# A change to a kernel

A Trainium2 kernel in raw Bass. Each change is traced through the code before it is run; then its result is given, and at the end why.

## The inputs

The reference program's inputs, by name, type and shape:

~~~text
L0_attn_x: float32 [1, 8192, 512]
L0_attn_wq: float32 [512, 512]
L0_attn_bq: float32 [512]
L0_attn_wk: float32 [512, 512]
L0_attn_bk: float32 [512]
L0_attn_wv: float32 [512, 512]
L0_attn_bv: float32 [512]
L0_attn_wbeta: float32 [512, 16]
L0_attn_bbeta: float32 [16]
L0_attn_wo: float32 [512, 512]
L0_attn_bo: float32 [512]
L0_attn_w1: float32 [512, 2048]
L0_attn_b1: float32 [2048]
L0_attn_w2: float32 [2048, 512]
L0_attn_b2: float32 [512]
L0_attn_ln1_scale: float32 [512]
L0_attn_ln2_scale: float32 [512]
L0_ffn_Win: float32 [512, 64]
L0_ffn_bin_: float32 [64]
L0_ffn_W1: float32 [64, 16]
L0_ffn_b1: float32 [64, 16]
L0_ffn_W2: float32 [64, 16]
L0_ffn_b2: float32 [64]
L0_ffn_Wout: float32 [64, 512]
L0_ffn_bout: float32 [512]
~~~

## The kernel

This version passes the check below. Parts that the changes do not touch are left out, as marked.

~~~python
import itertools
from contextlib import ExitStack
import concourse.bass as bass
import concourse.mybir as mybir
import numpy as np
F32 = mybir.dt.float32
F32R = mybir.dt.float32r
ALU = mybir.AluOpType
ACT = mybir.ActivationFunctionType
AX = mybir.AxisListType
P = 128
D = 512
NF = D // P
HEADS, HD = 16, 32
GROUPS = HEADS // 4
DFF = 2048
NM = DFF // P
TOK = 512
NB = TOK // P
SUP = 1024
CH = 32
NC = SUP // CH
NU = GROUPS * NC
TC = TOK // CH
TU = GROUPS * TC
P1, V1, K1, Q1, KT1 = range(5)
B2, P2, V2, K2, Q2 = range(5)
WIDE = 3 * CH
LN_EPS, RMS_EPS, NORM_EPS = 1e-5, 1e-6, 1e-6
SHORT = {"allow_slow_non_contiguous": True}
C_ID, C_GM, C_BD, C_EYE, C_POW, C_END = 0, 128, 192, 196, 228, 244
# ... lines 32 to 44 left out
class Lane:
    def __init__(self, sem):
        self.sem, self.count, self.work, self.waited = sem, 0, [], {}
    def do(self, issue, *waits):
        self.wait(*waits)
        self.count += 1
        self.work.append(("do", issue, None))
        return self.sem, self.count
    def wait(self, *waits):
        for w in waits:
            if w is None:
                continue
            if isinstance(w, list):
                self.wait(*w)
                continue
            sem, value = w
            if self.waited.get(id(sem), 0) < value:
                self.waited[id(sem)] = value
                self.work.append(("wait", sem, value))
    def dma(self, box, out, src, *waits, **kw):
        self.wait(*waits)
        box.count += 16
        self.work.append(("dma", (out, src, kw), box.sem))
        return box.sem, box.count
    def run(self, eng):
        for kind, what, arg in self.work:
            if kind == "wait":
                eng.wait_ge(what, arg)
            elif kind == "do":
                what(eng).then_inc(self.sem, 1)
            else:
                out, src, kw = what
                eng.dma_start(out, src, **kw).then_inc(arg, 16)
class Box:
    def __init__(self, sem):
        self.sem, self.count = sem, 0
def macaron(nc, a, consts, out, x1_d, z_d, heads_d, beta_d, lt_d):
    T = a["L0_attn_x"].shape[1]
    NT, NS = T // TOK, T // SUP
# ... lines 84 to 88 left out
    with top:
        def sem(name):
            return top.enter_context(nc.semaphore(name))
        def box(name):
            return Box(sem(name))
        pe, act, dve, pool, sp = (Lane(sem(f"s_{n}")) for n in ("pe", "act", "dve", "pool", "sp"))
        lanes = (pe, act, dve, pool, sp)
        def sbuf(stack, name, shape, dt=F32):
            return stack.enter_context(nc.sbuf_tensor(name, shape, dt))
        bank = [top.enter_context(nc.psum_tensor(f"bank{i}", [P, 512], F32)) for i in range(8)]
# ... lines 99 to 132 left out
        ready = [par, half_w, half_b, fold]
        def layernorm(buf, stats, mv, rs, nm, got, freed):
            for b in range(NB):
                t = dve.do(lambda e, b=b: e.bn_stats(stats[:, b, :], buf[:, b, :]), got)
                if b % 2:
                    yield
            def ag(e):
                for b in range(NB):
                    r = e.bn_aggr(mv[:, b, :], stats[:, b, :])
                return r
# ... lines 143 to 146 left out
            return dve.do(lambda e: e.scalar_tensor_tensor(nm[:, :], mv[:, :, 0], -1.0, rs[:, :],
                                                           ALU.mult, ALU.mult), t_rs)
        def apply_norm(dst, src, rs, nm, got, freed):
            return [act.do(lambda e, b=b: e.activation(dst[:, b, :], src[:, b, :], ACT.Identity,
                                                       bias=nm[:, b:b + 1], scale=rs[:, b:b + 1]),
                           got, freed) for b in range(NB)]
        def apply_norm_block(dst, src, rs, nm, b, got, freed):
            return act.do(lambda e: e.activation(dst[:, b, :], src[:, b, :], ACT.Identity, bias=nm[:, b:b + 1],
                                                 scale=rs[:, b:b + 1]), got, freed)
        def turn(src, f, bk, got):
            def go(e):
                for b in range(NB):
                    r = e.transpose(bank[bk][:, b * P:(b + 1) * P], src[:, b, f * P:(f + 1) * P], ident)
                return r
            return pe.do(go, got, par, bank_read[bk])
        def hidden(xT, got, bk, relu, g, g_free, R, key):
            def mm(e):
                for f in range(NF):
                    r = e.matmul(bank[bk][:, :], win[:, f, :], xT[:, f, :], start=f == 0, stop=f == NF - 1)
                return r
            R["win", key] = s = pe.do(mm, got, ready, bank_read[bk])
            acc = g_free
            for h in range(8):
# ... lines 170 to 176 left out
                else:
                    acc = dve.do(lambda e, h=h, rb=rb: e.scalar_tensor_tensor(
                        g[:, :], rb["t"][:, :], w2t[:, h:h + 1], g[:, :], ALU.mult, ALU.add), t, acc)
                rb["read"] = acc
                bank_read[bk] = t
                R["g", key] = acc
                if h % 2:
                    yield
        def ffn_out(g, got, buf, base, banks):
            done = []
            for b in range(NB):
                bk = banks[b % len(banks)]
                m = pe.do(lambda e, b=b, bk=bk: e.matmul(bank[bk][:, :], g[:, b * P:(b + 1) * P], wout[:, :],
                                                         start=True, stop=True), got, bank_read[bk])
                t = dve.do(lambda e, b=b, bk=bk: e.tensor_tensor(buf[:, b, :], bank[bk][:, :], buf[:, b, :],
                                                                 ALU.add), m, base)
                bank_read[bk] = t
                done.append(t)
            return done, m
        def add_row(buf, rowt, got):
            return [pool.do(lambda e, b=b: e.tensor_tensor(buf[:, b, :], buf[:, b, :], rowt[:, :], ALU.add),
                            got) for b in range(NB)]
        def load_split(pieces, stage, d_stage):
            last = []
            free = [None, None]
            for i, (src, hi, lo) in enumerate(pieces):
                s = stage[i % 2]
                n = hi.shape[-1]
                t = sp.dma(d_stage[i % 2], s[:, 0:n], src, free[i % 2])
                th = act.do(lambda e, s=s, hi=hi, n=n: e.activation(hi, s[:, 0:n], ACT.Copy), t)
                tl = dve.do(lambda e, s=s, hi=hi, lo=lo, n=n: e.tensor_tensor(lo, s[:, 0:n], hi, ALU.subtract),
                            th)
                free[i % 2] = tl
                last = [th, tl]
            return last
        def product(e, o, lhs, rhs, first, last):
            e.matmul(o, lhs[0], rhs[0], start=first, stop=False)
            e.matmul(o, lhs[0], rhs[1], start=False, stop=False)
            return e.matmul(o, lhs[1], rhs[0], start=False, stop=last)
        def flat(v):
            return v.rearrange("p u j -> p (u j)")
        def bd_build(lane, dst, src, n, *waits):
            return lane.do(lambda e: e.tensor_tensor(
                dst, src.unsqueeze(2).broadcast_to([P, n, 4, CH]),
                bdmask.unsqueeze(1).unsqueeze(3).broadcast_to([P, n, 4, CH]), ALU.mult), *waits)
        def bd_build_act(lane, dst, src, n, *waits):
            def go(e):
                for h in range(4):
                    r = e.activation(dst[:, :, h, :], src, ACT.Copy, scale=bdmask[:, h:h + 1])
                return r
            return lane.do(go, *waits)
        def barrier():
            now = [(ln.sem, ln.count) for ln in (pe, act, dve, pool) if ln.count]
            for ln in lanes:
                ln.wait(now)
        kinds = ("k", "q", "v")
        def projections():
            with ExitStack() as st:
                wp = {}
                hb = sbuf(st, "hb", [P, 5, TU, CH])
                rawk = sbuf(st, "rawk", [P, TU, CH])
                kbuf = sbuf(st, "kbuf", [P, TU, CH])
                kt = hb[:, KT1, :, :]
                ltb = sbuf(st, "ltb", [P, TU, CH])
                bs = sbuf(st, "bs", [P, TC, CH])
                bg = sbuf(st, "bg", [P, TC, GROUPS])
                nrm = sbuf(st, "nrm", [P, TU])
                rn = sbuf(st, "rn", [P, TU])
                bdk = [sbuf(st, f"bdk{i}", [P, 4, 4, CH]) for i in range(2)]
                stage = [flat(b[:, 0:TC, :]) for b in (kbuf, ltb)]
                d_stage = [box(f"d_stage{i}") for i in range(2)]
                pieces = []
                for n in kinds:
                    w = sbuf(st, f"w{n}_hi", [P, NF, D], F32R), sbuf(st, f"w{n}_lo", [P, NF, D], F32R)
                    wp[n] = w
                    pieces += [(a[f"L0_attn_w{n}"][k * P:(k + 1) * P, :], w[0][:, k, :], w[1][:, k, :])
                               for k in range(NF)]
                wbeta = rawk[:, 0:TC, :].rearrange("p (k x) c -> p k (x c)", k=NF)
                wb = sbuf(st, "wb_hi", [P, NF, P], F32R), sbuf(st, "wb_lo", [P, NF, P], F32R)
                bias = {n: sbuf(st, f"b{n}", [P, GROUPS]) for n in kinds}
                bbeta = sbuf(st, "bbeta", [P, 1])
                ln1 = sbuf(st, "ln1", [P, NF])
                d_w = box("d_w")
                z1 = pool.do(lambda e: e.memset(wbeta, 0.0))
                z2 = pool.do(lambda e: e.memset(bbeta[:, :], 0.0))
                wbraw = sbuf(st, "wbraw", [P, NF, HEADS])
                tw = sp.dma(d_w, wbraw[:, :, :], a["L0_attn_wbeta"].rearrange("(k p) h -> p k h", p=P), z2)
                for h in range(4):
                    tw = sp.dma(d_w, bbeta[32 * h:32 * h + GROUPS, :],
                                a["L0_attn_bbeta"].rearrange("(g h o) -> h g o", h=4, o=1)[h], **SHORT)
                for n in kinds:
                    tw = sp.dma(d_w, bias[n][:, :], a[f"L0_attn_b{n}"].rearrange("(g p) -> p g", p=P), **SHORT)
                tw = sp.dma(d_w, ln1[:, :], a["L0_attn_ln1_scale"].rearrange("(g p) -> p g", p=P), **SHORT)
                for h in range(4):
                    z1 = dve.do(lambda e, h=h: e.tensor_copy(wbeta[:, :, 32 * h:32 * h + GROUPS],
                                                             wbraw[:, :, h:HEADS:4]), tw, z1)
                t = act.do(lambda e: e.activation(wb[0][:, :, :], wbeta, ACT.Copy), z1)
                t2 = dve.do(lambda e: e.tensor_tensor(wb[1][:, :, :], wbeta, wb[0][:, :, :], ALU.subtract), t)
                w_ready = load_split(pieces, stage, d_stage) + [t, t2, tw]
                X = [sbuf(st, f"X{i}", [P, NB, D]) for i in range(2)]
                Y = [sbuf(st, f"Y{i}", [P, NB, D]) for i in range(2)]
                xT = sbuf(st, "xT", [P, NF, TOK])
                hT = sbuf(st, "hT_hi", [P, NF, TOK], F32R), sbuf(st, "hT_lo", [P, NF, TOK], F32R)
                relu = [dict(t=sbuf(st, f"relu{i}", [P, TOK]), read=None) for i in range(2)]
                g = [sbuf(st, f"g{i}", [P, TOK]) for i in range(2)]
                stats = [sbuf(st, f"stats{i}", [P, NB, 6]) for i in range(2)]
                mv = [sbuf(st, f"mv{i}", [P, NB, 2]) for i in range(2)]
                rs = [sbuf(st, f"rs{i}", [P, NB]) for i in range(2)]
                nm = [sbuf(st, f"nm{i}", [P, NB]) for i in range(2)]
                ri = sbuf(st, "ri", [P, NB])
                proj = [sbuf(st, f"proj{i}", [P, TOK]) for i in range(2)]
                d_x = [box(f"d_x{i}") for i in range(2)]
                d_x1 = [box(f"d_x1{i}") for i in range(2)]
                d_beta, d_lt = box("d_beta"), box("d_lt")
                d_hb = [box(f"d_hb{i}") for i in range(4)]
                T1 = {}
                x1_stored = [None, None]
                proj_read = [None, None]
                stored = {}
                def front(t):
                    i = t % 2
                    got = sp.dma(d_x[i], X[i][:, :, :], x_v[t], x1_stored[i])
                    yield
                    tn = yield from layernorm(X[i], stats[0], mv[0], rs[0], nm[0], got, T1.get(("xn", t - 1)))
                    xn, xb = [], []
                    for b in range(NB):
                        xn += [apply_norm_block(Y[i], X[i], rs[0], nm[0], b, tn, T1.get(("hturn", t - 2)))]
                        xb += [dve.do(lambda e, b=b: e.tensor_tensor(X[i][:, b, :], X[i][:, b, :], boutb[:, :],
                                                                     ALU.add), xn[-1], half_b)]
                        T1["xn", t], T1["xb", t] = xn, xb
                        yield
                turn_banks = itertools.cycle((3, 4, 5))
                def turn_x(t, f):
                    i, bk = t % 2, next(turn_banks)
                    T1["xturn", t] = m = turn(Y[i], f, bk, T1["xn", t])
                    T1["xT", t] = bank_read[bk] = act.do(
                        lambda e: e.activation(xT[:, f, :], bank[bk][:, :], ACT.Copy), m, T1.get(("win", t - 1)))
                def s2(t):
                    return hidden(xT, T1["xT", t], next(turn_banks), relu, g[t % 2], T1.get(("wout", t - 2)), T1, t)
                def s3(t):
                    i = t % 2
                    x1, m = ffn_out(g[i], T1["g", t], X[i], T1["xb", t], (6, 7))
                    T1["wout", t] = m
                    yield
                    x1_stored[i] = sp.dma(d_x1[i], x1_v[t], X[i][:, :, :], x1)
                    tn = yield from layernorm(X[i], stats[1], mv[1], rs[1], nm[1], x1, T1.get(("h", t - 1)))
                    q = dve.do(lambda e: e.tensor_tensor(ri[:, :], rs[1][:, :], rs[1][:, :], ALU.mult), tn,
                               T1.get(("h", t - 1)))
                    q = dve.do(lambda e: e.tensor_tensor(ri[:, :], ri[:, :], mv[1][:, :, 1], ALU.mult), q)
                    q = dve.do(lambda e: e.tensor_scalar(ri[:, :], ri[:, :], RMS_EPS, None, ALU.add), q)
                    q = pool.do(lambda e: e.tensor_tensor(ri[:, :], ri[:, :], neg_half, ALU.pow), q)
                    yield
                    h, y = [], []
                    for b in range(NB):
                        y.append(apply_norm_block(Y[i], X[i], rs[1], nm[1], b, tn, T1["xturn", t]))
                        h.append(dve.do(lambda e, b=b: e.tensor_scalar(Y[i][:, b, :], Y[i][:, b, :], ri[:, b:b + 1],
                                                                       None, ALU.mult), y, q))
                        if b % 2:
                            yield
                    T1["h", t] = h
                    x1_stored[i] = [x1_stored[i], y]
                def turn_h(t, f):
                    hi, lo = hT
                    bk, free = next(turn_banks), T1.get(("proj", t - 1))
                    T1["hturn", t] = m = turn(Y[t % 2], f, bk, T1["h", t])
                    th = act.do(lambda e: e.activation(hi[:, f, :], bank[bk][:, :], ACT.Copy,
                                                       scale=ln1[:, f:f + 1]), m, free, tw)
                    T1["hT", t, f] = bank_read[bk] = dve.do(lambda e: e.scalar_tensor_tensor(
                        lo[:, f, :], bank[bk][:, :], ln1[:, f:f + 1], hi[:, f, :], ALU.mult, ALU.subtract),
                        m, th, free)
                def units(g4):
                    return slice(g4 * TC, (g4 + 1) * TC)
                turns = iter(range(1 << 30))
                def product_of(t, kind, g4=0):
                    n = next(turns)
                    bk, slot = n % 3, n % 2
                    w = wb if kind == "b" else wp[kind]
                    c = slice(g4 * P, (g4 + 1) * P)
                    for f in range(NF):
                        m = pe.do(lambda e, f=f: product(e, bank[bk][:, :], (w[0][:, f, c], w[1][:, f, c]),
                                                         (hT[0][:, f, :], hT[1][:, f, :]), f == 0, f == NF - 1),
                                  T1["hT", t, f], w_ready, bank_read[bk] if f == 0 else None)
                    T1["proj", t] = m
                    u = units(g4)
                    dst, free = {"b": (proj[slot][:, :], proj_read[slot]),
                                 "v": (proj[slot][:, :], proj_read[slot]),
                                 "k": (flat(rawk[:, u, :]), T1.get(("bd", t - 1, g4))),
                                 "q": (flat(hb[:, Q1, u, :]), [stored.get("q"), T1.get(("gram", t - 1, g4))])}[kind]
                    ev = act.do(lambda e: e.activation(
                        dst, bank[bk][:, :], ACT.Sigmoid if kind == "b" else ACT.Identity,
                        bias=bbeta[:, 0:1] if kind == "b" else bias[kind][:, g4:g4 + 1]), m, free)
                    bank_read[bk] = ev
                    if kind == "b":
                        q = dve.do(lambda e: e.transpose(bs[:, :, :].rearrange("p c g -> p (c g)"), proj[slot][:, :]),
                                   ev, T1.get(("kb", t - 1)), T1.get("bg"))
                        proj_read[slot] = q
                        T1["bs", t] = q
                        q = pool.do(lambda e: e.tensor_copy(bg[:, :, :], bs[:, :, 0:GROUPS]), q, stored.get("b"))
                        T1["bg"] = q
                        stored["b"] = sp.dma(d_beta, beta_d[t], bg[:, :, :], q)
                    elif kind == "v":
                        proj_read[slot] = dve.do(lambda e: e.transpose(flat(hb[:, V1, u, :]), proj[slot][:, :]),
                                                 ev, stored.get("v"))
                        T1["v", t] = proj_read[slot]
                    else:
                        T1[kind, t, g4] = ev
                def prepare(t, g4):
                    u = units(g4)
                    K = hb[:, K1, u, :]
                    q = dve.do(lambda e: e.transpose(flat(K), flat(rawk[:, u, :])), T1["k", t, g4], stored.get("k"),
                               T1.get(("gram", t - 1, g4)))
                    sq = act.do(lambda e: e.activation(kbuf[:, u, :], K, ACT.Square), q,
                                T1.get(("kbT", t - 1, g4)), w_ready)
                    yield
                    q = dve.do(lambda e: e.tensor_reduce(nrm[:, u], kbuf[:, u, :], AX.X, ALU.add), sq)
                    q = pool.do(lambda e: e.tensor_tensor(nrm[:, u], nrm[:, u], pos_half.broadcast_to([P, TC]),
                                                          ALU.pow), q)
                    yield
                    q = dve.do(lambda e: e.tensor_scalar(nrm[:, u], nrm[:, u], NORM_EPS, None, ALU.add), q)
                    q = dve.do(lambda e: e.reciprocal(rn[:, u], nrm[:, u]), q)
                    kn = dve.do(lambda e: e.tensor_tensor(K, K, rn[:, u].unsqueeze(2).broadcast_to([P, TC, HD]),
                                                          ALU.mult), q)
                    T1["kb", t] = kb = pool.do(lambda e: e.tensor_tensor(
                        kbuf[:, u, :], K, bs[:, :, g4:g4 + 1].broadcast_to([P, TC, HD]), ALU.mult), kn, T1["bs", t])
                    T1["kT", t, g4] = dve.do(lambda e: e.transpose(flat(hb[:, KT1, u, :]), flat(K)), kn)
                    T1["kn", t] = kn
                    yield
                    T1["kbT", t, g4] = dve.do(lambda e: e.transpose(flat(rawk[:, u, :]), flat(kbuf[:, u, :])), kb)
                    if g4 == GROUPS - 1:
                        stored["k"] = sp.dma(d_hb[2], heads_d[t, :, K1, :, :], hb[:, K1, :, :], T1["kn", t])
                    yield
                def spread(t, u):
                    k = (u // 4) % 2
                    build = bd_build if k else bd_build_act
                    T1["bd", t, u // TC] = T1["bdk", k] = build(
                        pool if k else act, bdk[k][:, :, :, :], rawk[:, u:u + 4, :], 4, T1["kbT", t, u // TC], T1.get(("bdu", k)))
                def gram(t, u):
                    k, g4 = (u // 4) % 2, u // TC
                    bk = 6 + k
                    def mm(e):
                        for n in range(4):
                            r = e.matmul(bank[bk][:, n * WIDE:(n + 1) * WIDE].rearrange("p (s i) -> p s i", s=3),
                                         bdk[k][:, n, :, :].rearrange("p h j -> p (h j)"),
                                         hb[:, K1:KT1 + 1, u + n, :], start=True, stop=True)
                        return r
                    m = pe.do(mm, T1["bdk", k], T1["kT", t, g4], T1["q", t, g4], bank_read[bk])
                    T1["bdu", k] = m
                    gb = bank[bk][:, 0:4 * WIDE].rearrange("p (u s i) -> p u s i", s=3, i=CH)
                    t1 = dve.do(lambda e: e.tensor_tensor(
                        ltb[:, u:u + 4, :], gb[:, :, 2, :], gmask[:, 0:1, :].broadcast_to([P, 4, CH]), ALU.mult),
                        m, stored.get("lt"))
                    t2 = dve.do(lambda e: e.tensor_tensor(
                        hb[:, P1, u:u + 4, :], gb[:, :, 1, :], gmask[:, 1:2, :].broadcast_to([P, 4, CH]),
                        ALU.mult), m, stored.get("pv"))
                    bank_read[bk] = [t1, t2]
                    T1["gram", t, g4] = m
                    if u == TU - 4:
                        stored["lt"] = sp.dma(d_lt, lt_d[t // 2, :, :, (t % 2) * TC:(t % 2 + 1) * TC, :],
                                              ltb[:, :, :].rearrange("p (g c) i -> p g c i", g=GROUPS), t1)
                        stored["pv"] = sp.dma(d_hb[0], heads_d[t, :, P1, :, :], hb[:, P1, :, :], t2)
                def finish(*chains):
                    for c in chains:
                        for _ in c:
                            pass
                for t in (0, 1):
                    finish(front(t))
                    for f in range(NF):
                        turn_x(t, f)
                    if t == 0:
                        finish(s2(0), s3(0))
                        for f in range(NF):
                            turn_h(0, f)
                relus = s2(1)
                for t in range(NT):
                    chains, all_chains = [], []
                    def start(chain):
                        chains.append(chain)
                        all_chains.append(chain)
                    def tick():
                        for c in list(chains):
                            if next(c, 0) == 0:
                                chains.remove(c)
                    if t + 1 < NT:
                        start(relus)
                    product_of(t, "b")
                    tick()
                    for g4 in range(GROUPS):
                        product_of(t, "k", g4)
                        tick()
                        start(prepare(t, g4))
                        if g4 == 1 and t + 1 < NT:
                            start(s3(t + 1))
                        product_of(t, "v", g4)
                        if g4 == 2 and t + 2 < NT:
                            start(front(t + 2))
                        tick()
                    stored["v"] = sp.dma(d_hb[3], heads_d[t, :, V1, :, :], hb[:, V1, :, :], T1["v", t])
                    spread(t, 0)
                    spread(t, 4)
                    for g4 in range(GROUPS):
                        product_of(t, "q", g4)
                        tick()
                        for u in range(g4 * TC, (g4 + 1) * TC, 4):
                            if g4 < GROUPS - 1:
                                gram(t, u)
                                spread(t, u + 8)
                    stored["q"] = sp.dma(d_hb[1], heads_d[t, :, Q1, :, :], hb[:, Q1, :, :], T1["q", t, GROUPS - 1])
                    finish(*all_chains)
                    last = [("g", TU - TC + 4 * n) for n in range(4)]
                    for what, n in (("h", 0), last[0], ("h", 1), last[1], ("x", 0), ("h", 2), last[2], ("x", 1),
                                    ("h", 3), last[3], ("x", 2), ("x", 3)):
                        if what == "g":
                            gram(t, n)
                            if n + 8 < TU:
                                spread(t, n + 8)
                        elif what == "h" and t + 1 < NT:
                            turn_h(t + 1, n)
                        elif what == "x" and t + 2 < NT:
                            turn_x(t + 2, n)
                    if t + 2 < NT:
                        relus = s2(t + 2)
                return [stored["b"], stored["lt"], stored["pv"], stored["v"], stored["q"], stored["k"], x1_stored]
        stored1 = projections()
        barrier()
        for ln in lanes:
            ln.wait(stored1)
        def delta():
            with ExitStack() as st:
                wo = sbuf(st, "wo", [P, NF, D])
                bo = sbuf(st, "bo", [P, D])
                hd = [sbuf(st, f"hd{i}", [P, 5, TU, CH]) for i in range(2)]
                bg = [sbuf(st, f"bg2{i}", [P, TC, GROUPS]) for i in range(2)]
                lt = [sbuf(st, f"lt{i}", [P, NU, CH]) for i in range(2)]
                sysb = sbuf(st, "sysb", [P, CH, 4, CH])
                tmp = sbuf(st, "tmp", [P, 4 * 16 * 15])
                bdn = [sbuf(st, f"bdn{i}", [P, 4, 4, CH]) for i in range(2)]
                bdu = [sbuf(st, f"bdu{i}", [P, 4, 4, CH]) for i in range(2)]
                bdr = [sbuf(st, f"bdr{i}", [P, 4, 4, CH]) for i in range(2)]
                ur = [sbuf(st, f"ur{i}", [P, 4, 2, HD]) for i in range(2)]
                op = [sbuf(st, f"op{i}", [P, 4, 2, HD]) for i in range(3)]
                gt = [sbuf(st, f"gt{i}", [P, 4, CH]) for i in range(3)]
                psi = [sbuf(st, f"psi{i}", [P, 4, HD]) for i in range(3)]
                fi = [sbuf(st, f"fi{i}", [P, 4, HD]) for i in range(3)]
                sT = [sbuf(st, f"sT{i}", [P, 4, HD]) for i in range(2)]
                oT = [sbuf(st, f"oT{i}", [P, GROUPS, P]) for i in range(2)]
                x1b = [sbuf(st, f"x1b{i}", [P, D]) for i in range(2)]
                zb = [sbuf(st, f"zb{i}", [P, D]) for i in range(2)]
# ... lines 524 to 526 left out
                nm2 = [sbuf(st, f"nm2{i}", [P, 1]) for i in range(2)]
                d_wo = box("d_wo")
                d_hd = [box(f"d_hd{i}") for i in range(2)]
                d_ltl = [box(f"d_ltl{i}") for i in range(2)]
                d_x1b = [box(f"d_x1b{i}") for i in range(2)]
                d_z = [box(f"d_z{i}") for i in range(2)]
                E = {}
                def load_tile(t):
                    i = t % 2
                    free = E.get(("tile", t - 2))
                    sp.dma(d_hd[i], hd[i][:, P2:Q2 + 1, :, :], heads_d[t], free)
                    got = sp.dma(d_hd[i], bg[i][:, :, :], beta_d[t], E.get(("hd", t - 2)))
                    E["hd", t] = [got]
                    yield
                    for g4 in range(GROUPS):
                        u = slice(g4 * TC, (g4 + 1) * TC)
                        E["hd", t] = [got, pool.do(lambda e, g4=g4, u=u: e.tensor_tensor(
                            hd[i][:, B2, u, :], hd[i][:, K2, u, :],
                            bg[i][:, :, g4:g4 + 1].broadcast_to([P, TC, HD]), ALU.mult), got, free)]
                        yield
                def solver(s):
                    L = lt[s % 2]
                    got = sp.dma(d_ltl[s % 2], L[:, :, :].rearrange("p (g c) i -> p g c i", g=GROUPS), lt_d[s],
                                 E.get(("lt", s - 2)))
                    yield
                    yield
                    yield
                    for i4 in range(0, CH, 4):
                        bk = 2 + (i4 // 4) % 2
                        def go(e, i4=i4, bk=bk):
                            for n in range(4):
                                r = e.transpose(bank[bk][:, n * P:(n + 1) * P], L[:, :, i4 + n], ident)
                            return r
                        m = pe.do(go, got, bank_read[bk])
                        ev = act.do(lambda e, i4=i4, bk=bk: e.activation(
                            sysb[:, i4:i4 + 4, :, :].rearrange("p i h j -> p (i h j)"), bank[bk][:, :], ACT.Copy),
# ... lines 563 to 566 left out
                    N = sysb[:, :, :, :].rearrange("p i h j -> p h i j")
# ... lines 568 to 579 left out
                        def back(e, i4=i4, bk=bk):
                            for n in range(4):
                                r = e.transpose(bank[bk][:, n * P:(n + 1) * P],
                                                sysb[:, i4 + n, :, :].rearrange("p h j -> p (h j)"), ident)
                            return r
# ... lines 585 to 592 left out
                def unit(b, c, n):
                    return b.rearrange("p (g c) j -> p g c j", g=GROUPS)[:, :, c % n, :]
                def lhs(b):
                    return b.rearrange("p h j -> p (h j)")
                UR, OUT_U, OUT_R = 4, 5, 1
                def wide(bk, n):
                    return bank[bk][:, n * WIDE:(n + 1) * WIDE].rearrange("p (s j) -> p s j", s=3)
                def narrow(bk):
                    return bank[bk][:, 0:4 * WIDE].rearrange("p (g s j) -> p g s j", g=4, s=3)
                def spread(c):
                    s, k = c // NC, c % 2
                    E["lt", s] = E["n", k] = bd_build(pool, bdn[k][:, :, :, :], unit(lt[s % 2][:, :, :], c, NC), 4,
                                                      E["nt", s], E.get(("bdn", k)))
                def products(c):
                    k, h = c % 2, hd[(c // TC) % 2]
                    def mm(e):
                        for n in range(4):
                            r = e.matmul(wide(UR, n), lhs(bdn[k][:, n, :, :]), h[:, V2:Q2 + 1, n * TC + c % TC, :],
                                         start=True, stop=True)
                        return r
# ... lines 613 to 625 left out
                    def mm(bd, bk, made):
                        def go(e):
                            for n in range(4):
                                r = e.matmul(wide(bk, n), lhs(bd[k][:, n, :, :]), h[:, B2:V2 + 1, n * TC + c % TC, :],
                                             start=True, stop=True)
                            return r
                        return pe.do(go, made, E["hd", c // TC], bank_read[bk])
# ... lines 633 to 649 left out
                def turn_psi(c):
                    r = c % 3
                    E["psi", r] = dve.do(lambda e: e.transpose(psi[r][:, :, :], op[r][:, :, B2, :]), E["op", r],
                                         E.get(("st", r)))
                def tiles(e, bk, lhsT, rhs):
                    for n in range(4):
                        for h in range(4):
                            r = slice(32 * h, 32 * h + 32)
                            i = e.matmul(bank[bk][r, n * 32:(n + 1) * 32], lhsT[r, n, :], rhs[r, n, :],
                                         start=True, stop=True)
                    return i
                def step(c):
                    k, r = c % 2, c % 3
                    m = pe.do(lambda e: tiles(e, 6, fi[r], sT[k]), E["fi", r], E["state"], bank_read[6])
                    E["step", r] = m
                    E["state"] = E["st", r] = bank_read[6] = dve.do(lambda e: e.tensor_tensor(
                        sT[1 - k][:, :, :], bank[6][:, 0:P].rearrange("p (g d) -> p g d", g=4),
                        psi[r][:, :, :], ALU.add), m, E["psi", r], E.get(("sread", 1 - k)))
                def across_pe(c):
                    k, r = c % 2, c % 3
                    E["sg", r] = E["sread", k] = pe.do(lambda e: tiles(e, 7, sT[k], gt[r]), E["gt", r], bank_read[7])
                def across_rest(c):
                    r, o2 = c % 3, (c // 4) % 2
                    E["o", r] = E["oT", o2] = bank_read[7] = dve.do(lambda e: e.tensor_tensor(
                        oT[o2][:, :, (c % 4) * CH:(c % 4 + 1) * CH],
                        bank[7][:, 0:P].rearrange("p (g d) -> p g d", g=4),
                        op[r][:, :, P2, :], ALU.add), E["sg", r], E["op", r],
                        E.get(("wo", o2)) if c % 4 == 0 else None)
# ... lines 678 to 708 left out
                def advance(gen, n):
                    return sum(1 for _ in zip(range(n), gen)) == n
# ... lines 711 to 762 left out
        def dense():
            with ExitStack() as st:
# ... lines 765 to 771 left out
                Z = sbuf(st, "Z", [P, NB, D])
                S = sbuf(st, "S", [P, NB, D])
                H = sbuf(st, "H", [P, NB, D])
# ... lines 775 to 797 left out
                R = {}
                def front(t):
                    got = sp.dma(d_Z, Z[:, :, :], z_v[t], R.get("s"), R.get("hs"))
                    def sq(e):
                        for b in range(NB):
                            r = e.activation(H[:, b, :], Z[:, b, :], ACT.Square, accum_out=ss[:, b:b + 1])
                        return r
                    q = act.do(sq, got, R.get("xturn"), R.get("hs"))
                    q = dve.do(lambda e: e.tensor_scalar(ss[:, :], ss[:, :], 1.0 / D, RMS_EPS, ALU.mult, ALU.add), q)
                    q = pool.do(lambda e: e.tensor_tensor(ss[:, :], ss[:, :], neg_half, ALU.pow), q)
                    h = [dve.do(lambda e, b=b: e.tensor_scalar(H[:, b, :], Z[:, b, :], ss[:, b:b + 1], None,
                                                               ALU.mult), q) for b in range(NB)]
                    R["hs"] = h
                    for f in range(NF):
                        bk = 6 + f % 2
                        m = turn(H, f, bk, h)
                        th = act.do(lambda e, f=f, bk=bk: e.activation(hT[0][:, f, :], bank[bk][:, :], ACT.Copy,
                                                                       scale=ln2[:, f:f + 1]), m, R.get("w1"), tw)
                        tl = dve.do(lambda e, f=f, bk=bk: e.scalar_tensor_tensor(
                            hT[1][:, f, :], bank[bk][:, :], ln2[:, f:f + 1], hT[0][:, f, :], ALU.mult, ALU.subtract),
                            th)
                        bank_read[bk] = tl
                    R["hT"], R["hturn"] = tl, m
                def residual(t):
                    got = sp.dma(d_S, S[:, :, :], x1_v[t], R.get("out"))
                    q = [pool.do(lambda e, b=b: e.tensor_tensor(S[:, b, :], S[:, b, :], Z[:, b, :], ALU.add), got)
                         for b in range(NB)]
                    R["s"] = q
                    R["sb"] = add_row(S, b2b, [q, tw])
                def mlp_up(m):
                    bk, k = m % 2, m % 2
                    def mm(e):
                        c = slice(m * P, (m + 1) * P)
                        for f in range(NF):
                            r = product(e, bank[bk][:, :], (w1[0][:, f, c], w1[1][:, f, c]),
                                        (hT[0][:, f, :], hT[1][:, f, :]), f == 0, f == NF - 1)
                        return r
# ... lines 835 to 843 left out
                def mlp_down(m):
                    k = m % 2
                    def mm(e):
                        for b in range(NB):
                            r = product(e, bank[2 + b][:, :], [x[:, b * P:(b + 1) * P] for x in gh[k]],
                                        (w2[0][:, m, :], w2[1][:, m, :]), m == 0, m == NM - 1)
                        return r
                    t = pe.do(mm, R["up", m], bank_read[2:6] if m == 0 else None)
                    R["gh", k], R["down"] = t, t
                def x2(t):
                    ends = []
                    for b in range(NB):
                        q = dve.do(lambda e, b=b: e.tensor_tensor(S[:, b, :], bank[2 + b][:, :], S[:, b, :], ALU.add),
                                   R["down"], R["sb"])
                        bank_read[2 + b] = q
                        ends.append(q)
                    R["x2"] = ends
# ... lines 861 to 872 left out
                def ffn_mid(t):
                    return hidden(xT, R["xT"], 6, relu, g, R.get("wout"), R, 0)
                def ffn_end(t):
                    x3, R["wout"] = ffn_out(g, R["g", 0], S, R["xb"], (7,))
                    R["out"] = sp.dma(d_out, out_v[t], S[:, :, :], x3)
                def run(c):
                    for _ in c:
                        pass
# ... lines 881 to 906 left out
        def _(eng):
            sp.run(eng)
        @block.scalar
        def _(eng):
            act.run(eng)
        @block.vector
        def _(eng):
            dve.run(eng)
        @block.gpsimd
        def _(eng):
            pool.run(eng)
        @block.tensor
        def _(eng):
            pe.run(eng)
_INS = ['L0_attn_x', 'L0_attn_wq', 'L0_attn_bq', 'L0_attn_wk', 'L0_attn_bk', 'L0_attn_wv', 'L0_attn_bv',
# ... lines 922 to 924 left out
def kernel(**inputs):
# ... lines 926 to 932 left out
    for name in _INS:
        v = _np.ascontiguousarray(inputs[name])
        arrays[f"in_{name}"] = v
        args[name] = nc.dram_tensor(f"in_{name}", v.shape, _mybir.dt.from_np(v.dtype), kind="ExternalInput").ap()
    arrays["consts"] = shape_constants()
    consts = nc.dram_tensor("consts", arrays["consts"].shape, f32, kind="ExternalInput").ap()
    shape = inputs['L0_attn_x'].shape
    T = shape[1]
    out = nc.dram_tensor("out", shape, f32, kind="ExternalOutput").ap()
    x1_d = nc.dram_tensor("x1_scratch", (T, D), f32).ap()
    z_d = nc.dram_tensor("z_scratch", (T, D), f32).ap()
    heads_d = nc.dram_tensor("heads_scratch", (T // TOK, P, 4, TU, CH), f32).ap()
    beta_d = nc.dram_tensor("beta_scratch", (T // TOK, P, TC, GROUPS), f32).ap()
    lt_d = nc.dram_tensor("lt_scratch", (T // SUP, P, GROUPS, NC, CH), f32).ap()
# ... lines 947 to 950 left out
~~~

## The check

Each version is built for the chip and then run in the instruction-level simulator with its race detector on. The run must end, and the outputs must be finite and agree with the reference within bounds. A version can fail by a data race, a semaphore race, a deadlock, NaN or inf, wrong values, a read of memory that it has not written, or a refusal by the build. The simulator fills memory that was never written with NaN and refuses most reads of bytes that still belong to an earlier tile.

## Change 1, to the kernel above

~~~diff
--- before.py
+++ after.py
@@ -239,7 +239,7 @@
                 kt = hb[:, KT1, :, :]
                 ltb = sbuf(st, "ltb", [P, TU, CH])
                 bs = sbuf(st, "bs", [P, TC, CH])
-                bg = sbuf(st, "bg", [P, TC, GROUPS])
+                bg = [sbuf(st, f"bg{i}", [P, TC, GROUPS]) for i in range(2)]
                 nrm = sbuf(st, "nrm", [P, TU])
                 rn = sbuf(st, "rn", [P, TU])
                 bdk = [sbuf(st, f"bdk{i}", [P, 4, 4, CH]) for i in range(2)]
@@ -287,8 +287,9 @@
                 proj = [sbuf(st, f"proj{i}", [P, TOK]) for i in range(2)]
                 d_x = [box(f"d_x{i}") for i in range(2)]
                 d_x1 = [box(f"d_x1{i}") for i in range(2)]
-                d_beta, d_lt = box("d_beta"), box("d_lt")
-                d_hb = [box(f"d_hb{i}") for i in range(4)]
+                d_beta = [box(f"d_beta{i}") for i in range(2)]
+                d_lt = box("d_lt")
+                d_hb = {n: box(f"d_hb_{n}") for n in "pvkq"}
                 T1 = {}
                 x1_stored = [None, None]
                 proj_read = [None, None]
@@ -361,55 +362,64 @@
                     dst, free = {"b": (proj[slot][:, :], proj_read[slot]),
                                  "v": (proj[slot][:, :], proj_read[slot]),
                                  "k": (flat(rawk[:, u, :]), T1.get(("bd", t - 1, g4))),
-                                 "q": (flat(hb[:, Q1, u, :]), [stored.get("q"), T1.get(("gram", t - 1, g4))])}[kind]
+                                 "q": (flat(hb[:, Q1, u, :]), [stored.get(("q", g4)), T1.get(("gram", t - 1, g4))])}[kind]
                     ev = act.do(lambda e: e.activation(
                         dst, bank[bk][:, :], ACT.Sigmoid if kind == "b" else ACT.Identity,
                         bias=bbeta[:, 0:1] if kind == "b" else bias[kind][:, g4:g4 + 1]), m, free)
                     bank_read[bk] = ev
                     if kind == "b":
                         q = dve.do(lambda e: e.transpose(bs[:, :, :].rearrange("p c g -> p (c g)"), proj[slot][:, :]),
-                                   ev, T1.get(("kb", t - 1)), T1.get("bg"))
+                                   ev, T1.get(("bg", t - 1)))
                         proj_read[slot] = q
-                        T1["bs", t] = q
-                        q = pool.do(lambda e: e.tensor_copy(bg[:, :, :], bs[:, :, 0:GROUPS]), q, stored.get("b"))
-                        T1["bg"] = q
-                        stored["b"] = sp.dma(d_beta, beta_d[t], bg[:, :, :], q)
+                        q = pool.do(lambda e: e.tensor_copy(bg[t % 2][:, :, :], bs[:, :, 0:GROUPS]), q,
+                                    stored.get(("b", t % 2)), T1.get(("kb", t - 2)))
+                        T1["bg", t] = q
+                        stored["b", t % 2] = sp.dma(d_beta[t % 2], beta_d[t], bg[t % 2][:, :, :], q)
                     elif kind == "v":
                         proj_read[slot] = dve.do(lambda e: e.transpose(flat(hb[:, V1, u, :]), proj[slot][:, :]),
-                                                 ev, stored.get("v"))
-                        T1["v", t] = proj_read[slot]
+                                                 ev, stored.get(("v", g4)))
+                        store(t, "v", V1, g4, proj_read[slot])
+                    elif kind == "q":
+                        T1["q", t, g4] = ev
+                        store(t, "q", Q1, g4, ev)
                     else:
-                        T1[kind, t, g4] = ev
+                        T1["k", t, g4] = ev
+                def store(t, kind, slot, g4, got):
+                    u = units(g4)
+                    stored[kind, g4] = sp.dma(d_hb[kind], heads_d[t, :, slot, u, :], hb[:, slot, u, :], got)
                 def prepare(t, g4):
                     u = units(g4)
                     K = hb[:, K1, u, :]
-                    q = dve.do(lambda e: e.transpose(flat(K), flat(rawk[:, u, :])), T1["k", t, g4], stored.get("k"),
-                               T1.get(("gram", t - 1, g4)))
+                    q = dve.do(lambda e: e.transpose(flat(K), flat(rawk[:, u, :])), T1["k", t, g4],
+                               stored.get(("k", g4)), T1.get(("gram", t - 1, g4)))
+                    yield
                     sq = act.do(lambda e: e.activation(kbuf[:, u, :], K, ACT.Square), q,
                                 T1.get(("kbT", t - 1, g4)), w_ready)
                     yield
                     q = dve.do(lambda e: e.tensor_reduce(nrm[:, u], kbuf[:, u, :], AX.X, ALU.add), sq)
                     q = pool.do(lambda e: e.tensor_tensor(nrm[:, u], nrm[:, u], pos_half.broadcast_to([P, TC]),
                                                           ALU.pow), q)
+                    yield
                     yield
                     q = dve.do(lambda e: e.tensor_scalar(nrm[:, u], nrm[:, u], NORM_EPS, None, ALU.add), q)
                     q = dve.do(lambda e: e.reciprocal(rn[:, u], nrm[:, u]), q)
                     kn = dve.do(lambda e: e.tensor_tensor(K, K, rn[:, u].unsqueeze(2).broadcast_to([P, TC, HD]),
                                                           ALU.mult), q)
                     T1["kb", t] = kb = pool.do(lambda e: e.tensor_tensor(
-                        kbuf[:, u, :], K, bs[:, :, g4:g4 + 1].broadcast_to([P, TC, HD]), ALU.mult), kn, T1["bs", t])
+                        kbuf[:, u, :], K, bg[t % 2][:, :, g4:g4 + 1].broadcast_to([P, TC, HD]), ALU.mult), kn,
+                        T1["bg", t])
                     T1["kT", t, g4] = dve.do(lambda e: e.transpose(flat(hb[:, KT1, u, :]), flat(K)), kn)
-                    T1["kn", t] = kn
+                    store(t, "k", K1, g4, kn)
+                    yield
                     yield
                     T1["kbT", t, g4] = dve.do(lambda e: e.transpose(flat(rawk[:, u, :]), flat(kbuf[:, u, :])), kb)
-                    if g4 == GROUPS - 1:
-                        stored["k"] = sp.dma(d_hb[2], heads_d[t, :, K1, :, :], hb[:, K1, :, :], T1["kn", t])
                     yield
                 def spread(t, u):
                     k = (u // 4) % 2
                     build = bd_build if k else bd_build_act
                     T1["bd", t, u // TC] = T1["bdk", k] = build(
-                        pool if k else act, bdk[k][:, :, :, :], rawk[:, u:u + 4, :], 4, T1["kbT", t, u // TC], T1.get(("bdu", k)))
+                        pool if k else act, bdk[k][:, :, :, :], rawk[:, u:u + 4, :], 4, T1["kbT", t, u // TC],
+                        T1.get(("bdu", k)))
                 def gram(t, u):
                     k, g4 = (u // 4) % 2, u // TC
                     bk = 6 + k
@@ -424,16 +434,16 @@
                     gb = bank[bk][:, 0:4 * WIDE].rearrange("p (u s i) -> p u s i", s=3, i=CH)
                     t1 = dve.do(lambda e: e.tensor_tensor(
                         ltb[:, u:u + 4, :], gb[:, :, 2, :], gmask[:, 0:1, :].broadcast_to([P, 4, CH]), ALU.mult),
-                        m, stored.get("lt"))
+                        m, stored.get(("lt", g4)))
                     t2 = dve.do(lambda e: e.tensor_tensor(
                         hb[:, P1, u:u + 4, :], gb[:, :, 1, :], gmask[:, 1:2, :].broadcast_to([P, 4, CH]),
-                        ALU.mult), m, stored.get("pv"))
+                        ALU.mult), m, stored.get(("p", g4)))
                     bank_read[bk] = [t1, t2]
                     T1["gram", t, g4] = m
-                    if u == TU - 4:
-                        stored["lt"] = sp.dma(d_lt, lt_d[t // 2, :, :, (t % 2) * TC:(t % 2 + 1) * TC, :],
-                                              ltb[:, :, :].rearrange("p (g c) i -> p g c i", g=GROUPS), t1)
-                        stored["pv"] = sp.dma(d_hb[0], heads_d[t, :, P1, :, :], hb[:, P1, :, :], t2)
+                    if u % TC == TC - 4:
+                        stored["lt", g4] = sp.dma(d_lt, lt_d[t // 2, :, g4, (t % 2) * TC:(t % 2 + 1) * TC, :],
+                                                  ltb[:, units(g4), :], t1)
+                        store(t, "p", P1, g4, t2)
                 def finish(*chains):
                     for c in chains:
                         for _ in c:
@@ -446,56 +456,89 @@
                         finish(s2(0), s3(0))
                         for f in range(NF):
                             turn_h(0, f)
-                relus = s2(1)
-                for t in range(NT):
-                    chains, all_chains = [], []
-                    def start(chain):
-                        chains.append(chain)
-                        all_chains.append(chain)
-                    def tick():
-                        for c in list(chains):
-                            if next(c, 0) == 0:
-                                chains.remove(c)
+                chains = [s2(1)]
+                prep = {}
+                def tick():
+                    for c in list(chains):
+                        if next(c, 0) == 0:
+                            chains.remove(c)
+                for t in range(NT + 1):
+                    now = t < NT
+                    if now:
+                        product_of(t, "b")
+                        if 1 <= t < NT - 1:
+                            chains.append(s2(t + 1))
+                        tick()
+                    for g4 in range(GROUPS):
+                        if now:
+                            product_of(t, "v", g4)
+                            tick()
+                        if t and g4:
+                            finish(prep[t - 1, g4])
+                            u = g4 * TC
+                            spread(t - 1, u)
+                            spread(t - 1, u + 4)
+                            if now and g4 > 1:
+                                product_of(t, "q", g4 - 1)
+                                tick()
+                            gram(t - 1, u)
+                            spread(t - 1, u + 8)
+                            gram(t - 1, u + 4)
+                            spread(t - 1, u + 12)
+                            if now and g4 > 1:
+                                product_of(t, "k", g4 - 1)
+                                prep[t, g4 - 1] = prepare(t, g4 - 1)
+                                chains.append(prep[t, g4 - 1])
+                                tick()
+                            gram(t - 1, u + 8)
+                            gram(t - 1, u + 12)
+                        if now and g4 == 0:
+                            for kind in "qk":
+                                product_of(t, kind, g4)
+                                if kind == "k":
+                                    prep[t, g4] = prepare(t, g4)
+                                    chains.append(prep[t, g4])
+                                tick()
+                        if g4 == 0 and t + 1 < NT:
+                            x1_chain = s3(t + 1)
+                            chains.append(x1_chain)
+                        if g4 == 1 and t + 2 < NT:
+                            x_chain = front(t + 2)
+                            chains.append(x_chain)
+                    if not now:
+                        break
+                    if t == 0:
+                        for g4 in (1, 2):
+                            for kind in "qk":
+                                product_of(t, kind, g4)
+                                if kind == "k":
+                                    prep[t, g4] = prepare(t, g4)
+                                    chains.append(prep[t, g4])
+                                tick()
+                    for kind in "qk":
+                        product_of(t, kind, GROUPS - 1)
+                        if kind == "k":
+                            prep[t, GROUPS - 1] = prepare(t, GROUPS - 1)
+                            chains.append(prep[t, GROUPS - 1])
+                        tick()
                     if t + 1 < NT:
-                        start(relus)
-                    product_of(t, "b")
-                    tick()
-                    for g4 in range(GROUPS):
-                        product_of(t, "k", g4)
-                        tick()
-                        start(prepare(t, g4))
-                        if g4 == 1 and t + 1 < NT:
-                            start(s3(t + 1))
-                        product_of(t, "v", g4)
-                        if g4 == 2 and t + 2 < NT:
-                            start(front(t + 2))
-                        tick()
-                    stored["v"] = sp.dma(d_hb[3], heads_d[t, :, V1, :, :], hb[:, V1, :, :], T1["v", t])
+                        finish(x1_chain)
+                    if t + 2 < NT:
+                        finish(x_chain)
+                    finish(prep[t, 0])
                     spread(t, 0)
                     spread(t, 4)
-                    for g4 in range(GROUPS):
-                        product_of(t, "q", g4)
-                        tick()
-                        for u in range(g4 * TC, (g4 + 1) * TC, 4):
-                            if g4 < GROUPS - 1:
-                                gram(t, u)
-                                spread(t, u + 8)
-                    stored["q"] = sp.dma(d_hb[1], heads_d[t, :, Q1, :, :], hb[:, Q1, :, :], T1["q", t, GROUPS - 1])
-                    finish(*all_chains)
-                    last = [("g", TU - TC + 4 * n) for n in range(4)]
-                    for what, n in (("h", 0), last[0], ("h", 1), last[1], ("x", 0), ("h", 2), last[2], ("x", 1),
-                                    ("h", 3), last[3], ("x", 2), ("x", 3)):
+                    for what, n in (("h", 0), ("h", 1), ("g", 0), ("x", 0), ("h", 2), ("g", 1), ("x", 1), ("h", 3),
+                                    ("g", 2), ("x", 2), ("g", 3), ("x", 3)):
                         if what == "g":
-                            gram(t, n)
-                            if n + 8 < TU:
-                                spread(t, n + 8)
+                            gram(t, 4 * n)
+                            if n < 2:
+                                spread(t, 4 * n + 8)
                         elif what == "h" and t + 1 < NT:
                             turn_h(t + 1, n)
                         elif what == "x" and t + 2 < NT:
                             turn_x(t + 2, n)
-                    if t + 2 < NT:
-                        relus = s2(t + 2)
-                return [stored["b"], stored["lt"], stored["pv"], stored["v"], stored["q"], stored["k"], x1_stored]
+                return [list(stored.values()), x1_stored]
         stored1 = projections()
         barrier()
         for ln in lanes:
~~~

### Trace

1. Hunks in order.
- `bg` becomes two `[P, TC, GROUPS]` tiles (256 bytes each per partition).
- `d_beta` becomes two boxes; `d_lt` stays one; `d_hb` is still four boxes, now keyed by kind in "pvkq".
- `product_of`: the waits on `stored` become per `g4`; `bs` now waits on `("bg", t - 1)`; `bg[t % 2]` waits on its store and on `("kb", t - 2)`; the v and q stores become per group.
- `store` is new: one DMA per (kind, g4) on `d_hb[kind]`.
- `prepare`: extra yields; kb reads `bg[t % 2]`; the K1 store is per group.
- `spread`: a line break only.
- `gram`: the lt and P1 stores are per group, on `d_lt` and `d_hb["p"]`.
- The main loop is re-pipelined over NT + 1 trips; grams of groups 1 to 3 of tile t move to trip t+1.
- The return value is `list(stored.values())`.

2. Space and names. Constants: CH=32, TC=16, TU=64. `bg` grows by 256 bytes and one semaphore is added. The printed tiles of `projections` add up to roughly 196,000 bytes against about 212,992 usable; the tiles outside are partly unseen. Growth this small gives no cause for a refusal.

3. `bg` and `bs`. Could `bg[t % 2]` be overwritten while tile t-2's kb reads it or its DMA reads it? The copy waits `stored.get(("b", t % 2)), T1.get(("kb", t - 2))`. All four kb of tile t-2 are emitted by trip t-1, where `finish(prep[t - 1, g4])` refers to tile t-2 for groups 1 to 3. Pool counts rise in order, so the last kb covers the others. `bs` is read only by the Pool copy, and its rewrite waits on `("bg", t - 1)`. Each `d_beta` box has one DMA outstanding. Closed.

4. Chain order. Could `s3(t + 1)` start on a partial `g`? `hidden` yields after h=1,3,5,7. Ticks in trip t: b, v0, q0, k0, four in all, so h=7 is emitted by the k0 tick. Only then is `x1_chain` appended, and its first advance comes at v1. Its `T1["g", t]` is therefore the final one. At t=0 the initial `chains = [s2(1)]` takes the same four ticks. Closed.

5. `prepare` reuse. `prepare(t,1)` is created on trip t at g4=2, after `finish(prep[t-1,1])` at g4=1, so its `("kbT", t - 1, 1)` exists. `prepare(t,0)` follows `finish(prep[t, 0])` of the previous trip. For rawk, `product_of(t,"k",1)` waits on `("bd", t-1, 1)`; spreads 16, 20, 24, 28 were all emitted at g4=1. The last of these is the Pool build of u=28. The final ACT read at u=24 is ahead of the ACT evacuation: gram(t-1, 24) waited for it on PE before the product whose `m` the evacuation waits on, and the same ACT/Pool pairing stood in the previous version. The last group, `product_of(t, kind, 3)`, comes after gram(t-1, 48..60). Closed.

6. bdk slots. At the end of trip t: spread 0, 4; gram 0, spread 8; gram 1, spread 12; gram 2; gram 3. Trip t+1, g4=1: spread 16 (k=0), 20 (k=1), gram 16, spread 24, gram 20, spread 28, gram 24, gram 28. Each build waits `("bdu", k)` from the gram before it. On the drain trip t=NT, `now` is false, g4=0 does nothing and g4=1 to 3 drain the rest, then `break`. All waits name instructions emitted earlier, so the printed code shows no cycle.

7. Banks. Products take `n % 3`, turns and hidden 3 to 5, gram and ffn_out 6 and 7, all through `bank_read`. hT is rewritten by `turn_h(t + 1)` after `T1["proj", t]`, which is then the k3 product, the last reader. Closed.

8. Store shapes. `heads_d[t, :, slot, u, :]` is [128,16,32], as is `hb[:, slot, u, :]`. `lt_d[t // 2, :, g4, 16 columns, :]` is [128,16,32], as is `ltb[:, units(g4), :]`. The p store waits on t2 of u%16=12; DVE is one FIFO lane, so earlier writes are counted. Closed.

9. Semaphore counts of the group stores. For v on tile 0, `Lane.dma` does `box.count += 16`, so `stored["v",0]` is 16, `["v",1]` 32, `["v",2]` 48 and `["v",3]` 64, all on `d_hb["v"]`. Is DMA v1 issued only after DMA v0 has completed? Its only data wait is `got = proj_read[slot]`, the DVE transpose of v1. That transpose waits on `ev` and on `stored.get(("v", 1))`, which is None on tile 0. No SP wait in between names `d_hb["v"]`. So all four DMAs can be in flight at once.

10. The wait. On trip 1, `product_of(1, "v", 0)` emits the DVE transpose into hb V1 group 0 with `stored.get(("v", g4))`, that is `d_hb["v"] >= 16`. `Lane.waited` has no earlier entry for this semaphore on DVE, so the wait is really emitted. At that point the count may rise to 64 from four DMAs. On a box with several DMAs in flight the value 16 can be met by a mix, such as 8 engine increments of one and 8 of the next. The Trainium skill's DMA page says exactly this: with two DMAs in flight on one semaphore, a wait for the earlier one's value can pass on the later one's increments, and completion is not FIFO per issuing engine.

11. Does another edge order it? The DVE path to trip 1's v0 goes through the trip-1 products, `T1["hT",1,f]`, and SP loads on `d_x`. None of these waits on `d_hb["v"]`. The x load on SP is a later DMA on another semaphore; whether its completion also shows v0's is left open here. Likely not closed.

12. Same pattern elsewhere. q: ACT waits `stored["q",0]`=16 with 32 to 64 possibly outstanding. k: DVE waits 16 with others outstanding. lt: `d_lt` carries four group DMAs and gram's t1 waits on the first's value; p likewise. The exit list also waits value by value. In the previous version each of `d_hb[i]` and `d_lt` had one DMA per tile, and its rewriter waited for it before the next was issued, so values were unambiguous. The other multi-DMA boxes printed, `d_w` and `d_hd`, are waited on only at their final total.

13. Consequence. If such a wait passes early, the transpose overwrites hb bytes that the store still reads, so a data race would follow. The ambiguous wait itself is met first, and it needs no unlucky timing to be unordered.

14. Weighing. Pipelining, slots, banks and shapes hold on the printed lines; left-out bodies of `hidden` and `layernorm` are not relied on beyond their visible yields. The fault is the shared `d_hb[kind]` and `d_lt` with intermediate waits. The forecast is a semaphore race, first at the v store wait on tile 1 group 0; the remaining doubt is whether the detector treats DMAs on one queue as ordered.

Verdict before the run: it fails with a semaphore race (chance of passing: 24 in 100).

### Result

The version failed with a semaphore race.

~~~text
SemaphoreRace: DVE (I-6829) waits for semaphore $118 d_hb_k >= 16, which can be met by SP (I-125) (incremented it to 16) and also by SP (I-145) (incremented it to 64): on hardware the wait may pass after either.
~~~

## Trying a fix

Steps 9 to 12 found this fault; step 12 names the k case. DVE's wait I-6829 for `d_hb_k` >= 16 means group 0's store I-125, but I-145 may run beside it. Each store kind and `d_lt` need one box per group.

~~~diff
--- before.py
+++ after.py
@@ -289,6 +289,6 @@
                 d_x1 = [box(f"d_x1{i}") for i in range(2)]
                 d_beta = [box(f"d_beta{i}") for i in range(2)]
-                d_lt = box("d_lt")
-                d_hb = {n: box(f"d_hb_{n}") for n in "pvkq"}
+                d_lt = [box(f"d_lt{i}") for i in range(GROUPS)]
+                d_hb = {(n, i): box(f"d_hb_{n}{i}") for n in "pvkq" for i in range(GROUPS)}
                 T1 = {}
                 x1_stored = [None, None]
@@ -387,5 +387,5 @@
                 def store(t, kind, slot, g4, got):
                     u = units(g4)
-                    stored[kind, g4] = sp.dma(d_hb[kind], heads_d[t, :, slot, u, :], hb[:, slot, u, :], got)
+                    stored[kind, g4] = sp.dma(d_hb[kind, g4], heads_d[t, :, slot, u, :], hb[:, slot, u, :], got)
                 def prepare(t, g4):
                     u = units(g4)
@@ -442,5 +442,5 @@
                     T1["gram", t, g4] = m
                     if u % TC == TC - 4:
-                        stored["lt", g4] = sp.dma(d_lt, lt_d[t // 2, :, g4, (t % 2) * TC:(t % 2 + 1) * TC, :],
+                        stored["lt", g4] = sp.dma(d_lt[g4], lt_d[t // 2, :, g4, (t % 2) * TC:(t % 2 + 1) * TC, :],
                                                   ltb[:, units(g4), :], t1)
                         store(t, "p", P1, g4, t2)
~~~

Each new box has one DMA outstanding: the next tile's store of that group waits on a DVE or ACT result whose lane first waited for the previous store, so the later increment follows the wait. The exit list waits for each box's final total. Fifteen semaphores are added to the 256 on the core, of which some are reserved, where `d_hb_k` was number 118, and no SBUF. The remaining risk is a second fault in the reordered loop, though its slots and banks trace clean. Chance of passing: 86 in 100.

The patched version passed the check.

The run reported no further ambiguous wait: the patched version passed the simulator check but was not run on a chip. Boxes such as `d_w` and `d_stage` still carry several DMAs. The patch cures the fault. Only the k sharing was reported, so the new boxes for v, q, p and lt were not tested alone. It adds no wait and keeps the overlap of the group stores; it gives up fifteen semaphores.

## Why change 1 failed

The rule that decides it: a count on a shared semaphore says only how many increments came, not which DMA made them. The Trainium skill's DMA page says that the engines finish independently, and asks for one semaphore per in-flight slot. Before the change each `d_hb` box and `d_lt` carried one DMA per tile, and the next was issued only after a rewrite that had waited for it.

A chip can be harmed too: the rewrite may land on bytes that the store is still reading and put wrong data in `heads_d`. That corruption was not run.

The trace in hindsight. Steps 9 to 12 decided it: the four counts on one box, the missing SP wait and the cited DMA rule. The k case is listed in step 12 as "DVE waits 16 with others outstanding".

Step 14 is false in "first at the v store wait on tile 1 group 0": the message names the k box. On DVE the v wait is indeed issued earlier; why the checker named k is not shown. The result answers step 14's doubt whether DMAs on one queue count as ordered only for these two k stores: at this wait their increments do not.

Step 1 is incomplete where it gives the return value as `list(stored.values())`: the new line returns that list together with `x1_stored`.

Step 4 leaned on the partly omitted `hidden`, only for its printed yield.

Step 12 is inexact where it gives `d_w` and `d_hd` as the other multi-DMA boxes printed, waited on only at their final total. Each `d_stage` box carries six DMAs, each waited for at its own count, and is safe because `free` holds back the next. `d_hd` is waited on at each tile's total. The lt and p sharing that step 12 lists is a further instance of the fault, and the patched version lacks it.

To carry over. When one store per tile is split into several on the same semaphore, check each wait for an intermediate count: unless the waiting engine is already ordered after the DMAs that it counts, or the later DMAs are issued only after that wait or after the DMAs that it counts have completed, their increments can meet it, so wait for the total or give each in-flight piece its own semaphore.
